# A change to a kernel

A Trainium2 kernel in raw Bass. Each change is traced through the code before it is run; then its result is given, and at the end why.

## The inputs

The reference program's inputs, by name, type and shape:

~~~text
x: float32 [4096, 128]
adj: int32 [4096, 4096]
L0_gnn_W_gcn: float32 [127, 127]
L0_gnn_W_att: float32 [128, 128]
L0_gnn_a_att: float32 [256, 1]
L0_ffn_Wg: float32 [128, 8]
L0_ffn_bg: float32 [8]
L0_ffn_W1: float32 [8, 128, 512]
L0_ffn_b1: float32 [8, 512]
L0_ffn_W2: float32 [8, 512, 128]
L0_ffn_b2: float32 [8, 128]
~~~

## The kernel

This version passes the check below. Parts that the changes do not touch are left out, as marked.

~~~python
from contextlib import ExitStack
import numpy as np
import concourse.bass as bass
from concourse import mybir
F32 = mybir.dt.float32
F32R = mybir.dt.float32r
BF16 = mybir.dt.bfloat16
I32 = mybir.dt.int32
U32 = mybir.dt.uint32
ALU = mybir.AluOpType
ACT = mybir.ActivationFunctionType
AX_X = mybir.AxisListType.X
P = 128
N = 4096
D = 128
NT = N // P
GB = 4
NB = NT // GB
DC = D - 1
G = D + 1
E = 8
H = 512
HK = H // P
TOP = 2
REGION = N + P
SLOTS = 72
SPARE = SLOTS - TOP * N // P
ROW = D + 2
LN_EPS = 1e-5
THETA_MIN = float(np.float32(1.0 + 1e-7))
CL = THETA_MIN ** 2 - 1.0
ROOT_CL = CL ** 0.5
NORM2_MIN = 1e-30
SPREAD_MAX = 50.0
LN_SCALE = 2.0 ** 36
HALF_LN_SCALE = 18.0 * float(np.log(2.0))
CH = NT // 4
FCH = 4
NP = 8
PJ = NT // NP
QW = GB * P
PW = PJ * QW
RAWS = 4
PIECES = NB * NP
AHEAD = NP + RAWS
ZERO_PIECES = NB - 1
PARTS = 2
PART = F32R
class Steps:
    def __init__(self, eng, sem, start=0):
        self.eng, self.sem, self.base, self.n = eng, sem, start, 0
    def value(self):
        return self.base + self.n
    def did(self, ins):
        ins.then_inc(self.sem, 1)
        self.n += 1
    def settle(self):
        self.eng.wait_ge(self.sem, self.base + self.n)
    def step(self, ins):
        self.did(ins)
        self.settle()
def gnn_moe_kernel(nc, x_rows, xT_in, adjT, wg_in, wgT_in, wa_in, waT_in, a2_in, gate_in, bg_in, w1_in, b1_in, w2_in, b2_in, out):
    disp = nc.dram_tensor("disp", [E * REGION + SPARE * P, ROW], F32).ap()
    unit = nc.dram_tensor("unit", [2 * ZERO_PIECES + 1, P, PW], I32).ap()
    planes = nc.dram_tensor("planes", [TOP * N + (E + SPARE) * P, D], F32).ap()
    with ExitStack() as ctx:
        def sb(name, shape, dt=F32):
            return ctx.enter_context(nc.sbuf_tensor(name, shape, dt))
        def sem(name):
            return ctx.enter_context(nc.semaphore(name))
        RAW, MASK, GS, SCR, XS = 0, 32768, 98304, 98304 + PARTS * NT * D * mybir.dt.size(PART), 0
        XS = SCR + 16640
        base = (nc.sbuf_base + 31) // 32 * 32
        arena = sb("arena", [P, (XS + NT * D * 4) // 4])
        def at(name, shape, dt, offset):
            return nc.alloc_sbuf_tensor_at(name, shape, dt, offset=base + offset)
        x = at("x", [P, NT, D], F32, XS)
        raw = at("raw", [P, RAWS, PW], I32, RAW)
        mask = at("mask", [P, NP, PW], PART, MASK)
        g = at("g", [P, PARTS, NT, D], PART, GS)
        xT = at("xT", [P, N], F32, GS)[:]
        gf = at("gf", [P, NT, D], F32, SCR)
# ... lines 83 to 100 left out
        grp = at("grp", [P, 5, P], F32, MASK + 16384)
        onesf, part_max, diag, row_max, h_sum = (grp[:, i, :] for i in range(5))
        gres = at("gres", [P, NT, D], F32, MASK + 32768)[:]
        unitz = at("unitz", [P, PW], I32, RAW)[:]
        unitd = at("unitd", [P, PJ, QW], I32, RAW + 8192)
        unitds = unitd[:].rearrange("p a i -> p (a i)")
        b1t = sb("b1t", [P, E * HK])
        b2b = sb("b2b", [P, E * D])
        spare = sb("spare", [P, SPARE, ROW])[:]
# ... lines 110 to 116 left out
        ident = sb("ident", [P, P])
# ... lines 118 to 128 left out
        nhalf = sb("nhalf", [P, 1])
# ... lines 130 to 137 left out
        vec = sb("vec", [P, 29, NT])
# ... lines 139 to 153 left out
        slot = sb("slot", [P, 2, TOP * GB], U32)
# ... lines 155 to 159 left out
        cnt = sb("cnt", [P, 5, E])
        cnti = sb("cnti", [P, 2, E], I32)
        yid = sb("yid", [P, 4], U32)
        carry = sb("carry", [P, 1])
        still = sb("still", [P, 6])
        cmpb = sb("cmpb", [P, SLOTS, E])[:]
        pad = sb("pad", [P, E, ROW])[:]
        ps = [ctx.enter_context(nc.psum_tensor(f"ps{i}", [P, 512], F32)) for i in range(8)]
# ... lines 168 to 170 left out
        s_adj = [sem(f"adj_in{i}") for i in range(RAWS)]
# ... lines 172 to 202 left out
        s_wr = sem("wide_rows_taken")
        s_wv = sem("wide_dve_steps")
        s_wu = sem("wide_identity")
        s_wk = sem("wide_first_masks")
        s_wuo = sem("wide_identity_out")
        s_ww = [sem(f"wide_window_in{k}") for k in range(RAWS)]
        s_gt = sem("g_tiles")
        s_gf = sem("g_full")
        s_gr = sem("g_rest")
        s_gp = [sem(f"g_part{k}") for k in range(PARTS)]
        s_mask = sem("mask_ready")
        s_at = sem("pieces_done")
        s_ev = sem("sums_evicted")
        s_po = sem("sums_turned")
        s_pf = sem("attention_taken")
# ... lines 218 to 271 left out
        block = ctx.enter_context(nc.Block())
        @block.sync
        def _(sp):
            def batch_rows(b, q):
                return adjT[bass.ds(GB * b, GB), :, PJ * P * q:PJ * P * (q + 1)].rearrange("k p n -> p k n")
            def piece(slot):
                return raw[:, slot, :].rearrange("p (k n) -> p k n", k=GB)
            sp.dma_start(waT[:], waT_in).then_inc(s_small, 16)
            sp.dma_start(a2[:], a2_in).then_inc(s_small, 16)
            sp.dma_start(wgT[0:DC, :], wgT_in).then_inc(s_small, 16)
            sp.dma_start(waq[0:DC, 0:D], wa_in).then_inc(s_small, 16)
            sp.dma_start(vraw[:, 0:DC], wg_in).then_inc(s_small, 16)
            for c in range(4):
                sp.dma_start(x[:, CH * c:CH * c + CH, :], x_rows[:, CH * c:CH * c + CH, :]).then_inc(s_x[c], 16)
                sp.dma_start(xT[:, 1024 * c:1024 * (c + 1)], xT_in[:, 1024 * c:1024 * (c + 1)]).then_inc(s_xT[c], 16)
            for n in range(RAWS):
                sp.dma_start(piece(n), batch_rows(0, n)).then_inc(s_adj[n], 16)
            sp.dma_start(gatew[:], gate_in).then_inc(s_gw, 16)
            sp.dma_start(bgb[:], bg_in.partition_broadcast(P)).then_inc(s_gw, 16)
            sp.dma_start(b1t[:], b1_in).then_inc(s_w, 16)
            sp.dma_start(b2b[:], b2_in.partition_broadcast(P)).then_inc(s_w, 16)
            for n in range(RAWS, AHEAD):
                sp.wait_ge(s_mask, n - RAWS + 1)
                sp.dma_start(piece(n % RAWS), batch_rows(n // NP, n % NP)).then_inc(s_adj[n % RAWS], 16)
            sp.wait_ge(s_flag, 1)
            wide = sp.value_load(flagi[0:1, 0:1], min_val=0, max_val=1)
            with sp.If(wide > 0):
                for k in range(RAWS):
                    sp.wait_ge(s_adj[k], 16 * (AHEAD // RAWS))
                with sp.Fori(0, NT) as t:
                    src = adjT[bass.ds(t, 1)].rearrange("a p n -> (a p) n")
                    sp.wait_ge(s_wr, t)
                    sp.dma_start(wide_adj, src).then_inc(s_wa, 16)
                sp.wait_ge(s_wu, 1)
                for n in range(2 * ZERO_PIECES + 1):
                    sp.dma_start(unit[n], unitds if n == ZERO_PIECES else unitz).then_inc(s_wuo, 16)
                sp.wait_ge(s_wuo, 16 * (2 * ZERO_PIECES + 1))
                for n in range(NP, AHEAD):
                    at_n = ZERO_PIECES + n // NP - n % NP
                    sp.dma_start(raw[:, n % RAWS, :], unit[at_n]).then_inc(s_ww[n % RAWS], 16)
                sp.wait_ge(s_wk, 1)
                for n in range(AHEAD, 2 * NP):
                    at_n = ZERO_PIECES + n // NP - n % NP
                    sp.wait_ge(s_mask, n - RAWS + 1)
                    sp.dma_start(raw[:, n % RAWS, :], unit[at_n]).then_inc(s_adj[n % RAWS], 16)
                with sp.Fori(2, NB) as b:
                    for q in range(NP):
                        src = unit[bass.ds(b + (ZERO_PIECES - q), 1)].rearrange("a p n -> (a p) n")
                        sp.wait_ge(s_mask, NP * b + (q - RAWS + 1))
                        sp.dma_start(raw[:, q % RAWS, :], src).then_inc(s_adj[q % RAWS], 16)
            with sp.Else():
                for n in range(AHEAD, 2 * NP):
                    sp.wait_ge(s_mask, n - RAWS + 1)
                    sp.dma_start(piece(n % RAWS), batch_rows(n // NP, n % NP)).then_inc(s_adj[n % RAWS], 16)
                with sp.Fori(2, NB) as b:
                    for q in range(NP):
                        src = batch_rows(b, q)
                        sp.wait_ge(s_mask, NP * b + (q - RAWS + 1))
                        sp.dma_start(piece(q % RAWS), src).then_inc(s_adj[q % RAWS], 16)
            sp.wait_ge(s_mask, PIECES - 2)
            sp.dma_start(w1, w1_in).then_inc(s_w, 16)
            sp.wait_ge(s_mask, PIECES)
            sp.dma_start(w2, w2_in).then_inc(s_w, 16)
            sp.wait_ge(s_pad, 1)
            for e in range(E):
                last = sp.value_load(padrow[0:1, e:e + 1], min_val=0, max_val=E * REGION - P)
                sp.dma_start(disp[bass.ds(last, P), :], pad[:, e, :]).then_inc(s_pd, 16)
            sp.wait_ge(s_spare, 16)
            sp.wait_ge(s_tab, 1)
            for i in range(2):
                sp.wait_ge(s_sc[i], 16 * TOP * GB * NB // 2)
            sp.wait_ge(s_pd, 16 * E)
            def load(s, j):
                rb = sp.value_load(tabi[0:1, 0, bass.ds(s, 1)], min_val=0, max_val=E * REGION + (SPARE - 1) * P)
                sp.dma_start(xs[:, j, :], disp[bass.ds(rb, P), :]).then_inc(s_xsw[j], 16)
            sp.wait_ge(s_at, PIECES)
            for s in range(8):
                load(s, s)
            with sp.Fori(1, SLOTS // 8) as o:
# ... lines 351 to 368 left out
        def _(pool):
            st = Steps(pool, s_pc)
            st.did(pool.memset(ident[:], 0.0))
            st.did(pool.memset(ones[:], 1.0))
            st.did(pool.memset(onesb[:], 1.0))
            st.did(pool.memset(nhalf[:], -HALF_LN_SCALE))
            st.did(pool.memset(hsum[:, D:G], float(N)))
            st.did(pool.memset(spare, 0.0))
            st.did(pool.memset(pad, 0.0))
            st.did(pool.iota(ia[:, 0:NT], pattern=[[P, NT]], base=0, channel_multiplier=1))
            st.settle()
            pool.affine_select(out=ident[:], in_=ident[:], compare_op=ALU.not_equal, fill=1.0,
                               base=0, pattern=[[-1, P]], channel_multiplier=1).then_inc(s_const, 1)
            st.did(pool.affine_select(out=ltri[:], in_=onesb[:], compare_op=ALU.is_gt, fill=0.0,
                                      base=0, pattern=[[1, P]], channel_multiplier=-1))
            st.did(pool.tensor_copy(tokid[:], ia[:, 0:NT]))
            st.settle()
            st.step(pool.iota(ia[:, 0:SLOTS], pattern=[[1, SLOTS]], base=0, channel_multiplier=0))
            st.did(pool.tensor_copy(slotno[:], ia[:, 0:SLOTS]))
            st.did(pool.tensor_copy(iota8[:], ia[:, 0:E]))
            st.settle()
            st.step(pool.iota(ia[:, 0:E], pattern=[[REGION, E]], base=0, channel_multiplier=0))
            st.did(pool.tensor_copy(region0[:], ia[:, 0:E]))
            st.did(pool.tensor_copy(run[:], ia[:, 0:E]))
            st.settle()
            st.step(pool.iota(ia[:, 0:SPARE], pattern=[[P, SPARE]], base=TOP * N + E * P, channel_multiplier=1))
            st.step(pool.tensor_copy(spare[:, :, D + 1], ia[:, 0:SPARE]))
            st.step(pool.iota(ia[:, 0:E], pattern=[[P, E]], base=TOP * N, channel_multiplier=1))
            pool.tensor_copy(pad[:, :, D + 1], ia[:, 0:E]).then_inc(s_const, 1)
            pool.wait_ge(s_const, 2)
            pool.dma_start(disp[E * REGION:, :].rearrange("(e p) r -> p e r", p=P), spare).then_inc(s_spare, 16)
            def pass_wait(i, done):
                pool.tensor_tensor(out=still[:, i:i + 1], in0=nhalf[:], in1=nhalf[:], op=ALU.add).then_inc(done, 1)
            with pool.Fori(0, NB // 2) as o:
                for par in range(2):
                    pool.wait_ge(s_sl, 2 * o + par + 1)
                    pass_wait(par, s_sp)
                    for c in range(TOP):
                        for k in range(GB):
                            i = c * GB + k
                            pool.indirect_dma_start(disp, bass.IndirectOffsetOnAxis(slot[:, par, i:i + 1], axis=0),
                                                    xrow[:, par, k, c, :], None).then_inc(s_sc[par], 16)
            with pool.Fori(0, SLOTS // 4) as o:
                for j in range(4):
                    s = 4 * o + j
                    pool.wait_ge(s_ys, s + 1)
                    pool.wait_ge(s_yi, s + 1)
                    pass_wait(2 + j, s_yp)
                    pool.indirect_dma_start(planes, bass.IndirectOffsetOnAxis(yid[:, j:j + 1], axis=0),
                                            ys[:, j, :], None).then_inc(s_yo[j], 16)
        @block.tensor
        def _(pe):
# ... lines 421 to 443 left out
            with pe.If(wide > 0):
# ... lines 445 to 448 left out
                with pe.Fori(0, NT) as t:
                    pe.wait_ge(s_wpm, t + 1)
                    pe.transpose(ps[0][:, 0:P], part_max, ident[:]).then_inc(s_wt, 1)
                    pe.wait_ge(s_wd, t + 1)
                    mmul(ps[1][:, 0:P], onesf, diag, start=True, stop=True).then_inc(s_wm, 1)
                    pe.wait_ge(s_wp, t + 2)
                    for j in range(NT):
                        m = mmul(ps[2][:, 0:D], ex_row[:, j * P:(j + 1) * P], gf[:, j, :], start=(j == 0), stop=(j == NT - 1))
                    m.then_inc(s_wo, 1)
            def attend_piece(b, q, par, parts=range(PARTS), wait_sums=True):
                pe.wait_ge(s_mask, NP * b + q + 1)
                if q == 0 and wait_sums:
                    pe.wait_ge(s_ev, b - 1)
                edges = mask[:, q, :].rearrange("p (k a i) -> p a k i", k=GB, a=PJ)
                for a in range(PJ):
                    for k in parts:
                        m = mmul(ps[par][:], g[:, k, PJ * q + a, :], edges[:, a],
                                 start=(q == 0 and a == 0 and k == 0), stop=(q == NP - 1 and a == PJ - 1 and k == PARTS - 1))
                if PARTS - 1 in parts:
                    m.then_inc(s_at, 1)
            def attend_first():
                for k in range(PARTS):
                    for q in range(NP):
                        if q % 2 == 0:
                            pe.wait_ge(s_gp[k], q // 2 + 1)
                        attend_piece(0, q, 0, (k,), False)
            def rows_of_sums(b, par):
                pe.wait_ge(s_ev, b + 1)
                if not (isinstance(b, int) and b < 1):
                    pe.wait_ge(s_pf, b)
                for k in range(GB):
                    m = mmul(ps[2 + k // 2][:, k % 2 * G:k % 2 * G + G], oT[:, par, k * P:(k + 1) * P], wpost[:],
                             start=True, stop=True)
                m.then_inc(s_po, 1)
            def sum_x():
                for t in range(NT):
                    m = mmul(ps[5][0:1, 0:D], vec[:, 15, t:t + 1], x[:, t, :], start=(t == 0), stop=(t == NT - 1))
                m.then_inc(s_u, 1)
            def spread_u():
                pe.wait_ge(s_ub, 1)
                mmul(ps[5][:, 128:256], ty[0:1, 1, :], ones[0:1, :], start=True, stop=True).then_inc(s_hp, 1)
# ... lines 490 to 492 left out
            def turn(b, par):
                pe.wait_ge(s_xl, b + 1)
                for k in range(GB):
                    m = pe.transpose(ps[4][:, k * P:(k + 1) * P], xrow[:, par, k, 0, 0:D], ident[:])
                m.then_inc(s_tt, 1)
            def gate(b):
                pe.wait_ge(s_ttc, b + 1)
                for k in range(GB):
                    m = mmul(ps[5][:, k * E:(k + 1) * E], xlT[:, k * P:(k + 1) * P], gatew[:], start=True, stop=True)
                m.then_inc(s_lg, 1)
            def places(b):
                pe.wait_ge(s_m, b + 1)
                for k in range(GB):
                    for i in range(k + 1):
                        mmul(ps[6][:, k * E:(k + 1) * E], (ltri if i == k else onesb)[:], both[:, i * E:(i + 1) * E],
                             start=(i == 0), stop=(i == k))
                for i in range(GB):
                    m = mmul(ps[6][:, GB * E:GB * E + E], onesb[:], both[:, i * E:(i + 1) * E],
                             start=(i == 0), stop=(i == GB - 1))
                m.then_inc(s_pr, 1)
            def batch(b, par, route=True):
                attend_piece(b, 0, par, wait_sums=not (isinstance(b, int) and b < 2))
                rows_of_sums(b - 1, 1 - par)
                if route:
                    turn(b - 3, 1 - par)
                attend_piece(b, 1, par)
                attend_piece(b, 2, par)
                if route:
                    gate(b - 3)
                attend_piece(b, 3, par)
                attend_piece(b, 4, par)
                attend_piece(b, 5, par)
                if route:
                    places(b - 3)
                attend_piece(b, 6, par)
                attend_piece(b, 7, par)
            attend_first()
            sum_x()
            spread_u()
# ... lines 532 to 588 left out
        def _(act):
            act.preload_act_table_set("natural_log_exp_and_others")
            st = Steps(act, s_as)
            def root(o, v):
                return ((o, v, ACT.Ln, dict(scale=LN_SCALE)), (o, o, ACT.Exp, dict(scale=0.5, bias=nhalf[:])))
            def functions(st, ready, n, done, *ops):
                act.wait_ge(ready, n)
                for i, (o, a, f, kw) in enumerate(ops):
                    ins = act.activation(o, a, f, **kw)
                    if i < len(ops) - 1:
                        st.step(ins)
                    else:
                        ins.then_inc(done, 1)
# ... lines 602 to 615 left out
            functions(st, s_va, 5, s_av, (vec[:, 20, :], vec[:, 9, :], ACT.Exp, {}))
            functions(st, s_va, 6, s_av, (vec[:, 14, :], vec[:, 14, :], ACT.Ln, {}))
            functions(st, s_va, 7, s_av, (vec[:, 23, :], vec[:, 22, :], ACT.Exp, dict(bias=mm[:, 6:7])))
            act.wait_ge(s_flag, 1)
            wide = act.value_load(flagi[0:1, 0:1], min_val=0, max_val=1)
            with act.If(wide > 0):
                with act.Fori(0, NT) as t:
                    act.wait_ge(s_wx, t + 1)
                    act.activation(ex_row, sc_row, ACT.Exp).then_inc(s_we, 1)
            for c in range(4):
                cs = slice(CH * c, CH * c + CH)
                act.wait_ge(s_gf, c + 1)
                act.activation(g[:, 0, cs, :], gf[:, cs, :], ACT.Copy).then_inc(s_gp[0], 1)
            def evict(b, par):
                act.wait_ge(s_at, NP * b + NP)
                act.activation(oT[:, par, :], ps[par][:], ACT.Copy).then_inc(s_ev, 1)
            def copy_turned(b):
                act.wait_ge(s_tt, b + 1)
                act.activation(xlT[:], ps[4][:], ACT.Copy).then_inc(s_ttc, 1)
            def gate_exp(b):
                act.wait_ge(s_dl, b + 1)
# ... lines 637 to 677 left out
            BAS, BCS = 10, 7
# ... lines 679 to 691 left out
            def batch(b, par, exp=True, route=True):
                lst, est = log_steps(b - 1), exp_steps(b - 2)
                evict(b - 1, 1 - par)
                if exp:
                    exp_norm(b - 2, est)
                if route:
                    copy_turned(b - 3)
                elu_exp(b - 1, 1 - par, lst)
                if exp:
                    square_x1(b - 2, par, est)
                square_y(b - 1)
                if route:
                    gate_exp(b - 3)
                log_roots(b - 1, lst)
                if exp:
                    deviation(b - 2, est)
                log_theta(b - 1)
                if exp:
                    normalise(b - 2, par)
                    assert est.n == BCS, est.n
                sigmoid(b - 1, 1 - par, lst)
                assert lst.n == BAS, lst.n
# ... lines 714 to 779 left out
        def _(v):
            st = Steps(v, s_vs)
            TT, TS, STT = v.tensor_tensor, v.tensor_scalar, v.scalar_tensor_tensor
# ... lines 783 to 802 left out
            def make_mask(b, q, first=False):
                v.wait_ge(s_adj[q % RAWS], 16 * (NP // RAWS) * b + 16 * (q // RAWS + 1))
                if not first:
                    v.wait_ge(s_at, NP * b + (q - NP + 1))
                TS(mask[:, q, :], raw[:, q % RAWS, :], 0, None, ALU.is_gt).then_inc(s_mask, 1)
            EV, OD = D // 2, DC - D // 2
            for c in range(4):
# ... lines 810 to 881 left out
            st.step(v.reduce_max(mm[0:2, 2:3], ps[4][0:2, 0:P], AX_X))
            TS(mm[0:2, 4:6], ident[0:2, 0:2], mm[0:2, 2:3], None, ALU.mult).then_inc(s_md, 1)
            make_mask(0, 5, True)
            v.wait_ge(s_mb, 2)
            TS(mm[:, 6:7], ps[4][:, 128:129], -1.0, None, ALU.mult).then_inc(s_va, 1)
            st.step(v.tensor_copy(mm[:, 7:8], ps[4][:, 129:130]))
            st.step(TT(mm[:, 7:8], mm[:, 7:8], mm[:, 6:7], ALU.subtract))
            TS(flagi[:], mm[:, 7:8], SPREAD_MAX, None, ALU.is_gt).then_inc(s_flag, 1)
            make_mask(0, 6, True)
            make_mask(0, 7, True)
            v.wait_ge(s_av, 7)
            st.step(TT(vec[:, 24, :], vec[:, 15, :], vec[:, 23, :], ALU.mult))
            st.step(TT(vec[:, 10, :], vec[:, 24, :], vec[:, 11, :], ALU.mult))
            def wide_softmax():
                st = Steps(v, s_wv)
                st.step(TT(vec[:, 28, :], vec[:, 15, :], vec[:, 11, :], ALU.mult))
                for t in range(NT):
                    st.did(TS(gf[:, t, :], x[:, t, :], vec[:, 15, t:t + 1], vec[:, 28, t:t + 1], ALU.mult, ALU.add))
                st.settle()
                st.did(TS(gf[:, :, 0], vec[:, 15, :], 0.0, 1.0, ALU.mult, ALU.add))
                st.step(v.tensor_scalar(vec[:, 22, :], vec[:, 22, :], ps[4][:, 129:130], 1.0, ALU.add, ALU.add))
                for k in range(RAWS):
                    v.wait_ge(s_adj[k], 16 * (AHEAD // RAWS))
                st.step(TS(onesf, ident[:], 0.0, 1.0, ALU.mult, ALU.add))
                v.tensor_copy(mm[:, 7:8], mm[:, 6:7]).then_inc(s_wp, 1)
                v.wait_ge(s_wo, 1)
                st.step(v.tensor_copy(tk[:, 0, 0:D], ps[3][:, 0:D]))
                logits = vec[:, 22, :].unsqueeze(2).to_broadcast([P, NT, P])
                scores = sc_row.rearrange("p (j i) -> p j i", i=P)
                with v.Fori(0, NT) as t:
                    loop = Steps(v, s_wv, st.n + WIDE * t)
                    v.wait_ge(s_wa, 16 * t + 16)
                    loop.step(TS(sc_row, wide_adj, 0, None, ALU.is_gt))
                    loop.step(TT(scores, scores, logits, ALU.mult))
                    v.reduce_max(part_max, sc_row.rearrange("p (j i) -> p i j", i=P), AX_X).then_inc(s_wpm, 1)
                    v.wait_ge(s_wt, t + 1)
                    loop.step(v.reduce_max(ta[:, 0, 0:1], ps[0][:, 0:P], AX_X))
                    TS(diag, ident[:], ta[:, 0, 0:1], None, ALU.mult).then_inc(s_wd, 1)
                    v.wait_ge(s_wm, t + 1)
                    loop.step(v.tensor_copy(row_max, ps[1][:, 0:P]))
                    loop.step(TT(scores, scores, row_max.unsqueeze(1).to_broadcast([P, NT, P]), ALU.subtract))
                    TS(sc_row, sc_row, 0.0, None, ALU.min).then_inc(s_wx, 1)
                    v.wait_ge(s_we, t + 1)
                    loop.step(TS(sc_row, wide_adj, 0, None, ALU.is_gt))
                    TT(ex_row, ex_row, sc_row, ALU.mult).then_inc(s_wp, 1)
                    v.wait_ge(s_wo, t + 2)
                    loop.step(v.tensor_copy(tk[:, 1, 0:D], ps[2][:, 0:D]))
                    loop.step(TS(ta[:, 0, 1:2], tk[:, 1, 0:1], 0.0, None, ALU.is_equal))
                    loop.step(STT(out=tk[:, 1, 0:D], in0=tk[:, 0, 0:D], scalar=ta[:, 0, 1:2], in1=tk[:, 1, 0:D],
                                  op0=ALU.mult, op1=ALU.add))
                    loop.step(v.reciprocal(ta[:, 0, 2:3], tk[:, 1, 0:1]))
                    TS(gres[:, bass.ds(t, 1), :], tk[:, 1:2, 0:D], ta[:, 0, 2:3], None, ALU.mult).then_inc(s_wr, 1)
                    assert loop.n <= WIDE
                v.wait_ge(s_wr, NT)
                end = Steps(v, s_wv, st.n + WIDE * NT)
                for t in range(NT):
                    v.tensor_copy(gf[:, t, :], gres[:, t, :]).then_inc(s_gt, 1)
                v.wait_ge(s_gt, NT)
                end.did(TS(vec[:, 23, :], vec[:, 23, :], 0.0, 1.0, ALU.mult, ALU.add))
                end.did(v.memset(unitz, 0))
                end.step(v.memset(unitds, 0))
                for a in range(PJ):
                    end.did(v.tensor_copy(unitd[:, a, a * P:(a + 1) * P], ident[:]))
                end.settle()
                end.did(TS(mask[:, 0, :], unitds, 0, None, ALU.is_gt))
                for q in range(1, NP):
                    end.did(TS(mask[:, q, :], unitz, 0, None, ALU.is_gt))
                v.wait_ge(s_wv, end.base + end.n)
                TS(carry[:], nhalf[:], 0.0, None, ALU.add).then_inc(s_wu, 1)
                for k in range(RAWS):
                    v.wait_ge(s_ww[k], 16)
                TS(carry[:], nhalf[:], 0.0, None, ALU.add).then_inc(s_wk, 1)
            WIDE = 10
            wide = v.value_load(flagi[0:1, 0:1], min_val=0, max_val=1)
            with v.If(wide > 0):
                wide_softmax()
            with v.Else():
                for t in range(NT):
                    TS(gf[:, t, :], x[:, t, :], vec[:, 24, t:t + 1], vec[:, 10, t:t + 1], ALU.mult, ALU.add).then_inc(s_gt, 1)
            for c in range(4):
                cs = slice(CH * c, CH * c + CH)
                v.wait_ge(s_gt, CH * c + CH)
                v.tensor_copy(gf[:, cs, 0], vec[:, 23, cs]).then_inc(s_gf, 1)
            for c in range(4):
                cs = slice(CH * c, CH * c + CH)
                v.wait_ge(s_gf, c + 1)
                v.wait_ge(s_gp[0], c + 1)
                TT(g[:, 1, cs, :], gf[:, cs, :], g[:, 0, cs, :], ALU.subtract).then_inc(s_gp[1], 1)
            def take(b):
                if not (isinstance(b, int) and b == 0):
                    v.wait_ge(s_e2, b)
                v.wait_ge(s_po, b + 1)
                v.tensor_copy(tk[:, 0:2, :].rearrange("p k g -> p (k g)"), ps[2][:, 0:2 * G]).then_inc(s_tk, 1)
                v.tensor_copy(tk[:, 2:4, :].rearrange("p k g -> p (k g)"), ps[3][:, 0:2 * G]).then_inc(s_pf, 1)
            def divide(b, st):
                v.wait_ge(s_tk, b + 1)
                v.wait_ge(s_pf, b + 1)
                st.step(TS(alone[:], tk[:, :, D:G], 0.0, None, ALU.is_equal))
                TS(carry[:], nhalf[:], 0.0, None, ALU.add)
                st.step(v.copy_predicated(tk[:], alone[:].to_broadcast([P, GB, G]),
                                          hsum[:].unsqueeze(1).to_broadcast([P, GB, G])))
                v.reciprocal(bv[:, 28, :], tk[:, :, D]).then_inc(s_e1, 1)
            def elu(b, par):
                v.wait_ge(s_e2, b + 1)
                STT(out=ty[:], in0=te[:, par], scalar=-1.0, in1=ta[:], op0=ALU.add, op1=ALU.add).then_inc(s_y1, 1)
# ... lines 987 to 1003 left out
            def exp_root(b, st):
                v.wait_ge(s_rc, 2 * b + 1)
                v.wait_ge(s_rca, 2 * b + 1)
                st.step(v.reciprocal(bt[:, 3, :], bv[:, 11, :]))
                st.step(STT(out=bt[:, 3, :], in0=bv[:, 10, :], scalar=0.5, in1=bt[:, 3, :], op0=ALU.mult, op1=ALU.mult))
                STT(out=bv[:, 11, :], in0=bv[:, 11, :], scalar=0.5, in1=bt[:, 3, :], op0=ALU.mult, op1=ALU.add).then_inc(s_rc, 1)
                v.wait_ge(s_rc, 2 * b + 2)
                st.step(v.reciprocal(bv[:, 15, :], bv[:, 11, :]))
            def residual(b, par, st):
                v.wait_ge(s_rca, 2 * b + 2)
                st.step(v.reciprocal(bv[:, 13, :], bv[:, 12, :]))
                st.step(TT(bv[:, 16, :], bv[:, 12, :], bv[:, 13, :], ALU.subtract))
                st.did(TT(bv[:, 14, :], bv[:, 12, :], bv[:, 13, :], ALU.add))
                st.step(STT(out=bv[:, 15, :], in0=bv[:, 16, :], scalar=0.5, in1=bv[:, 15, :], op0=ALU.mult, op1=ALU.mult))
                if not (isinstance(b, int) and b < 2):
                    v.wait_ge(s_xl, b - 1)
                for k in range(GB):
                    st.did(STT(out=x1[:, par, k:k + 1, 1:D], in0=te[:, par, k:k + 1, 1:D], scalar=bv[:, 15, k:k + 1],
                               in1=x[:, bass.ds(GB * b + k, 1), 1:D], op0=ALU.mult, op1=ALU.add))
                first = x[:, bass.ds(GB * b, GB), 0:1].rearrange("p t a -> p (t a)")
                STT(out=x1[:, par, :, 0], in0=bv[:, 14, :], scalar=0.5, in1=first, op0=ALU.mult, op1=ALU.add).then_inc(s_x1, 1)
# ... lines 1025 to 1035 left out
            def copy_turned(b):
                v.wait_ge(s_tt, b + 1)
                v.tensor_copy(xlT[:], ps[4][:]).then_inc(s_ttc, 1)
# ... lines 1039 to 1075 left out
            EA, EB, EC, CHO, PL = 2, 6, 15, 17, 4
            def elu_steps(b):
                return Steps(v, s_ea, EA * b)
# ... lines 1079 to 1086 left out
            def batch(b, par, exp=True, route=True):
                lst, est, cst = log_steps(b - 1), exp_steps(b - 2), choice_steps(b - 3)
                make_mask(b, 0)
                if exp:
                    exp_bound(b - 2)
                make_mask(b, 1)
                if exp:
                    exp_root(b - 2, est)
                take(b - 1)
                divide(b - 1, elu_steps(b - 1))
                make_mask(b, 2)
                make_mask(b, 3)
                if exp:
                    residual(b - 2, par, est)
                elu(b - 1, 1 - par)
                make_mask(b, 4)
                make_mask(b, 5)
                if route:
                    choice1(b - 3, 1 - par, cst)
                if exp:
                    variance(b - 2)
                log_bounds(b - 1, lst)
                if route:
                    choice2(b - 3, 1 - par, cst)
                if exp:
                    norm_scale(b - 2, par, est)
                log_roots(b - 1, lst)
                make_mask(b, 6)
                log_scale(b - 1)
                make_mask(b, 7)
                if route:
                    place(b - 3, 1 - par, place_steps(b - 3))
                assert lst.n == EB and (not exp or est.n == EC) and (not route or cst.n == CHO)
# ... lines 1120 to 1232 left out
def kernel(**inputs):
# ... lines 1234 to 1258 left out
    args = [nc.dram_tensor(f"in_{k}", v.shape, mybir.dt.from_np(v.dtype), kind="ExternalInput").ap() for k, v in arrays.items()]
    out = nc.dram_tensor("out", (N, D), F32, kind="ExternalOutput").ap()
# ... lines 1261 to 1264 left out
~~~

## The check

Each version is built for the chip and then run in the instruction-level simulator with its race detector on. The run must end, and the outputs must be finite and agree with the reference within bounds. A version can fail by a data race, a semaphore race, a deadlock, NaN or inf, wrong values, a read of memory that it has not written, or a refusal by the build. The simulator fills memory that was never written with NaN and refuses most reads of bytes that still belong to an earlier tile. The race detector takes semaphore waits and drains, with what follows from them, as order. Queue order serves between TensorE's matmuls and transposes, except in the row-tile case below; on another engine it does not order a compute instruction's write after an earlier compute instruction's read, whatever the distance. It also counts as data races, when nothing orders them, two engines on one PSUM bank and 32-partition quadrant, reads included; two matmuls from different row tiles of one tiling mode into one bank and quadrant; and two Pool instructions in which different Q7 cores both read or both write the same 16 partitions, the cores being counted from each operand's start partition. A wait on an engine's compute instruction covers its earlier compute instructions. Most reads of SBUF or PSUM bytes last written under another tensor's name are refused, padding included.

## Change 1, to the kernel above

~~~diff
--- before.py
+++ after.py
@@ -36,14 +36,16 @@
 HALF_LN_SCALE = 18.0 * float(np.log(2.0))
 CH = NT // 4
 FCH = 4
-NP = 8
-PJ = NT // NP
+HALF = NT // 2
+PW = HALF * P
+NP = 2 * GB
 QW = GB * P
-PW = PJ * QW
 RAWS = 4
 PIECES = NB * NP
 AHEAD = NP + RAWS
-ZERO_PIECES = NB - 1
+GCH = 4
+NGC = NT // GCH
+UNIT_AT = NT - 1
 PARTS = 2
 PART = F32R
 class Steps:
@@ -61,7 +63,7 @@
         self.settle()
 def gnn_moe_kernel(nc, x_rows, xT_in, adjT, wg_in, wgT_in, wa_in, waT_in, a2_in, gate_in, bg_in, w1_in, b1_in, w2_in, b2_in, out):
     disp = nc.dram_tensor("disp", [E * REGION + SPARE * P, ROW], F32).ap()
-    unit = nc.dram_tensor("unit", [2 * ZERO_PIECES + 1, P, PW], I32).ap()
+    unit = nc.dram_tensor("unit", [P, 2 * NT * P], I32).ap()
     planes = nc.dram_tensor("planes", [TOP * N + (E + SPARE) * P, D], F32).ap()
     with ExitStack() as ctx:
         def sb(name, shape, dt=F32):
@@ -101,9 +103,8 @@
         grp = at("grp", [P, 5, P], F32, MASK + 16384)
         onesf, part_max, diag, row_max, h_sum = (grp[:, i, :] for i in range(5))
         gres = at("gres", [P, NT, D], F32, MASK + 32768)[:]
-        unitz = at("unitz", [P, PW], I32, RAW)[:]
-        unitd = at("unitd", [P, PJ, QW], I32, RAW + 8192)
-        unitds = unitd[:].rearrange("p a i -> p (a i)")
+        unitz = at("unitz", [P, NT * P], I32, RAW)[:]
+        unitd = at("unitd", [P, P], I32, RAW + 16384)[:]
         b1t = sb("b1t", [P, E * HK])
         b2b = sb("b2b", [P, E * D])
         spare = sb("spare", [P, SPARE, ROW])[:]
@@ -206,12 +207,13 @@
         s_wk = sem("wide_first_masks")
         s_wuo = sem("wide_identity_out")
         s_ww = [sem(f"wide_window_in{k}") for k in range(RAWS)]
-        s_gt = sem("g_tiles")
-        s_gf = sem("g_full")
-        s_gr = sem("g_rest")
+        s_gt = sem("g_dve_tiles")
+        s_gu = sem("g_act_tiles")
+        s_gs = sem("g_scale_ready")
+        s_ge0 = sem("g_first_column")
         s_gp = [sem(f"g_part{k}") for k in range(PARTS)]
         s_mask = sem("mask_ready")
-        s_at = sem("pieces_done")
+        s_at = sem("halves_done")
         s_ev = sem("sums_evicted")
         s_po = sem("sums_turned")
         s_pf = sem("attention_taken")
@@ -272,10 +274,9 @@
         block = ctx.enter_context(nc.Block())
         @block.sync
         def _(sp):
-            def batch_rows(b, q):
-                return adjT[bass.ds(GB * b, GB), :, PJ * P * q:PJ * P * (q + 1)].rearrange("k p n -> p k n")
-            def piece(slot):
-                return raw[:, slot, :].rearrange("p (k n) -> p k n", k=GB)
+            def piece(n):
+                b, h, k = n // NP, n % NP // GB, n % GB
+                return adjT[GB * b + k, :, PW * h:PW * (h + 1)]
             sp.dma_start(waT[:], waT_in).then_inc(s_small, 16)
             sp.dma_start(a2[:], a2_in).then_inc(s_small, 16)
             sp.dma_start(wgT[0:DC, :], wgT_in).then_inc(s_small, 16)
@@ -285,14 +286,14 @@
                 sp.dma_start(x[:, CH * c:CH * c + CH, :], x_rows[:, CH * c:CH * c + CH, :]).then_inc(s_x[c], 16)
                 sp.dma_start(xT[:, 1024 * c:1024 * (c + 1)], xT_in[:, 1024 * c:1024 * (c + 1)]).then_inc(s_xT[c], 16)
             for n in range(RAWS):
-                sp.dma_start(piece(n), batch_rows(0, n)).then_inc(s_adj[n], 16)
+                sp.dma_start(raw[:, n, :], piece(n)).then_inc(s_adj[n], 16)
+            for n in range(RAWS, AHEAD):
+                sp.wait_ge(s_mask, n - RAWS + 1)
+                sp.dma_start(raw[:, n % RAWS, :], piece(n)).then_inc(s_adj[n % RAWS], 16)
             sp.dma_start(gatew[:], gate_in).then_inc(s_gw, 16)
             sp.dma_start(bgb[:], bg_in.partition_broadcast(P)).then_inc(s_gw, 16)
             sp.dma_start(b1t[:], b1_in).then_inc(s_w, 16)
             sp.dma_start(b2b[:], b2_in.partition_broadcast(P)).then_inc(s_w, 16)
-            for n in range(RAWS, AHEAD):
-                sp.wait_ge(s_mask, n - RAWS + 1)
-                sp.dma_start(piece(n % RAWS), batch_rows(n // NP, n % NP)).then_inc(s_adj[n % RAWS], 16)
             sp.wait_ge(s_flag, 1)
             wide = sp.value_load(flagi[0:1, 0:1], min_val=0, max_val=1)
             with sp.If(wide > 0):
@@ -302,32 +303,30 @@
                     src = adjT[bass.ds(t, 1)].rearrange("a p n -> (a p) n")
                     sp.wait_ge(s_wr, t)
                     sp.dma_start(wide_adj, src).then_inc(s_wa, 16)
+                def window(n):
+                    b, h, k = n // NP, n % NP // GB, n % GB
+                    first = UNIT_AT + HALF * h - (GB * b + k)
+                    return unit[:, first * P:first * P + PW]
                 sp.wait_ge(s_wu, 1)
-                for n in range(2 * ZERO_PIECES + 1):
-                    sp.dma_start(unit[n], unitds if n == ZERO_PIECES else unitz).then_inc(s_wuo, 16)
-                sp.wait_ge(s_wuo, 16 * (2 * ZERO_PIECES + 1))
+                sp.dma_start(unit[:, 0:UNIT_AT * P], unitz[:, 0:UNIT_AT * P]).then_inc(s_wuo, 16)
+                sp.dma_start(unit[:, UNIT_AT * P:NT * P], unitd).then_inc(s_wuo, 16)
+                sp.dma_start(unit[:, NT * P:2 * NT * P], unitz).then_inc(s_wuo, 16)
+                sp.wait_ge(s_wuo, 16 * 3)
                 for n in range(NP, AHEAD):
-                    at_n = ZERO_PIECES + n // NP - n % NP
-                    sp.dma_start(raw[:, n % RAWS, :], unit[at_n]).then_inc(s_ww[n % RAWS], 16)
+                    sp.dma_start(raw[:, n % RAWS, :], window(n)).then_inc(s_ww[n % RAWS], 16)
                 sp.wait_ge(s_wk, 1)
-                for n in range(AHEAD, 2 * NP):
-                    at_n = ZERO_PIECES + n // NP - n % NP
+                for n in range(AHEAD, PIECES):
                     sp.wait_ge(s_mask, n - RAWS + 1)
-                    sp.dma_start(raw[:, n % RAWS, :], unit[at_n]).then_inc(s_adj[n % RAWS], 16)
-                with sp.Fori(2, NB) as b:
-                    for q in range(NP):
-                        src = unit[bass.ds(b + (ZERO_PIECES - q), 1)].rearrange("a p n -> (a p) n")
-                        sp.wait_ge(s_mask, NP * b + (q - RAWS + 1))
-                        sp.dma_start(raw[:, q % RAWS, :], src).then_inc(s_adj[q % RAWS], 16)
+                    sp.dma_start(raw[:, n % RAWS, :], window(n)).then_inc(s_adj[n % RAWS], 16)
             with sp.Else():
                 for n in range(AHEAD, 2 * NP):
                     sp.wait_ge(s_mask, n - RAWS + 1)
-                    sp.dma_start(piece(n % RAWS), batch_rows(n // NP, n % NP)).then_inc(s_adj[n % RAWS], 16)
+                    sp.dma_start(raw[:, n % RAWS, :], piece(n)).then_inc(s_adj[n % RAWS], 16)
                 with sp.Fori(2, NB) as b:
                     for q in range(NP):
-                        src = batch_rows(b, q)
+                        src = adjT[bass.ds(GB * b + q % GB, 1), :, q // GB * PW:(q // GB + 1) * PW].rearrange("a p n -> (a p) n")
                         sp.wait_ge(s_mask, NP * b + (q - RAWS + 1))
-                        sp.dma_start(piece(q % RAWS), src).then_inc(s_adj[q % RAWS], 16)
+                        sp.dma_start(raw[:, q % RAWS, :], src).then_inc(s_adj[q % RAWS], 16)
             sp.wait_ge(s_mask, PIECES - 2)
             sp.dma_start(w1, w1_in).then_inc(s_w, 16)
             sp.wait_ge(s_mask, PIECES)
@@ -344,7 +343,7 @@
             def load(s, j):
                 rb = sp.value_load(tabi[0:1, 0, bass.ds(s, 1)], min_val=0, max_val=E * REGION + (SPARE - 1) * P)
                 sp.dma_start(xs[:, j, :], disp[bass.ds(rb, P), :]).then_inc(s_xsw[j], 16)
-            sp.wait_ge(s_at, PIECES)
+            sp.wait_ge(s_at, 2 * NB)
             for s in range(8):
                 load(s, s)
             with sp.Fori(1, SLOTS // 8) as o:
@@ -455,23 +454,29 @@
                     for j in range(NT):
                         m = mmul(ps[2][:, 0:D], ex_row[:, j * P:(j + 1) * P], gf[:, j, :], start=(j == 0), stop=(j == NT - 1))
                     m.then_inc(s_wo, 1)
-            def attend_piece(b, q, par, parts=range(PARTS), wait_sums=True):
-                pe.wait_ge(s_mask, NP * b + q + 1)
-                if q == 0 and wait_sums:
-                    pe.wait_ge(s_ev, b - 1)
-                edges = mask[:, q, :].rearrange("p (k a i) -> p a k i", k=GB, a=PJ)
-                for a in range(PJ):
-                    for k in parts:
-                        m = mmul(ps[par][:], g[:, k, PJ * q + a, :], edges[:, a],
-                                 start=(q == 0 and a == 0 and k == 0), stop=(q == NP - 1 and a == PJ - 1 and k == PARTS - 1))
-                if PARTS - 1 in parts:
+            def attend(b, h, par, first, last, wait_sums=False):
+                edges = mask[:, GB * h:GB * (h + 1), :].rearrange("p k (a i) -> p a k i", a=HALF)
+                if first == 0:
+                    pe.wait_ge(s_mask, NP * b + GB * (h + 1))
+                    if wait_sums:
+                        pe.wait_ge(s_ev, b - 1)
+                for a in range(first, last):
+                    for k in range(PARTS):
+                        m = mmul(ps[par][:], g[:, k, HALF * h + a, :], edges[:, a],
+                                 start=(h == 0 and a == 0 and k == 0), stop=(h == 1 and a == HALF - 1 and k == PARTS - 1))
+                if last == HALF:
                     m.then_inc(s_at, 1)
             def attend_first():
-                for k in range(PARTS):
-                    for q in range(NP):
-                        if q % 2 == 0:
-                            pe.wait_ge(s_gp[k], q // 2 + 1)
-                        attend_piece(0, q, 0, (k,), False)
+                for h in range(2):
+                    edges = mask[:, GB * h:GB * (h + 1), :].rearrange("p k (a i) -> p a k i", a=HALF)
+                    pe.wait_ge(s_mask, GB * (h + 1))
+                    for c in range(HALF // GCH):
+                        for k in range(PARTS):
+                            pe.wait_ge(s_gp[k], HALF // GCH * h + c + 1)
+                            for a in range(GCH * c, GCH * (c + 1)):
+                                m = mmul(ps[0][:], g[:, k, HALF * h + a, :], edges[:, a],
+                                         start=(h == 0 and a == 0 and k == 0), stop=(h == 1 and a == HALF - 1 and k == PARTS - 1))
+                    m.then_inc(s_at, 1)
             def rows_of_sums(b, par):
                 pe.wait_ge(s_ev, b + 1)
                 if not (isinstance(b, int) and b < 1):
@@ -511,21 +516,19 @@
                              start=(i == 0), stop=(i == GB - 1))
                 m.then_inc(s_pr, 1)
             def batch(b, par, route=True):
-                attend_piece(b, 0, par, wait_sums=not (isinstance(b, int) and b < 2))
+                Q = HALF // 4
+                attend(b, 0, par, 0, Q, wait_sums=not (isinstance(b, int) and b < 2))
                 rows_of_sums(b - 1, 1 - par)
                 if route:
                     turn(b - 3, 1 - par)
-                attend_piece(b, 1, par)
-                attend_piece(b, 2, par)
+                attend(b, 0, par, Q, 3 * Q)
                 if route:
                     gate(b - 3)
-                attend_piece(b, 3, par)
-                attend_piece(b, 4, par)
-                attend_piece(b, 5, par)
+                attend(b, 0, par, 3 * Q, HALF)
+                attend(b, 1, par, 0, 2 * Q)
                 if route:
                     places(b - 3)
-                attend_piece(b, 6, par)
-                attend_piece(b, 7, par)
+                attend(b, 1, par, 2 * Q, HALF)
             attend_first()
             sum_x()
             spread_u()
@@ -616,18 +619,32 @@
             functions(st, s_va, 5, s_av, (vec[:, 20, :], vec[:, 9, :], ACT.Exp, {}))
             functions(st, s_va, 6, s_av, (vec[:, 14, :], vec[:, 14, :], ACT.Ln, {}))
             functions(st, s_va, 7, s_av, (vec[:, 23, :], vec[:, 22, :], ACT.Exp, dict(bias=mm[:, 6:7])))
+            def split_g(source):
+                for c in range(NGC):
+                    cs = slice(GCH * c, GCH * (c + 1))
+                    if c % 2 == 0:
+                        if c + 1 < NGC:
+                            for t in range(GCH * (c + 1), GCH * (c + 2)):
+                                source(t).then_inc(s_gu, 1)
+                        act.wait_ge(s_ge0, 1)
+                        act.wait_ge(s_gt, GCH * (c // 2 + 1))
+                    else:
+                        act.wait_ge(s_gu, GCH * (c // 2 + 1))
+                    act.activation(g[:, 0, cs, :], gf[:, cs, :], ACT.Copy).then_inc(s_gp[0], 1)
             act.wait_ge(s_flag, 1)
             wide = act.value_load(flagi[0:1, 0:1], min_val=0, max_val=1)
             with act.If(wide > 0):
                 with act.Fori(0, NT) as t:
                     act.wait_ge(s_wx, t + 1)
                     act.activation(ex_row, sc_row, ACT.Exp).then_inc(s_we, 1)
-            for c in range(4):
-                cs = slice(CH * c, CH * c + CH)
-                act.wait_ge(s_gf, c + 1)
-                act.activation(g[:, 0, cs, :], gf[:, cs, :], ACT.Copy).then_inc(s_gp[0], 1)
+                act.wait_ge(s_wr, NT)
+                split_g(lambda t: act.activation(gf[:, t, 1:D], gres[:, t, 1:D], ACT.Copy))
+            with act.Else():
+                act.wait_ge(s_gs, 1)
+                split_g(lambda t: act.activation(gf[:, t, 1:D], x[:, t, 1:D], ACT.Identity,
+                                                 scale=vec[:, 24, t:t + 1], bias=vec[:, 10, t:t + 1]))
             def evict(b, par):
-                act.wait_ge(s_at, NP * b + NP)
+                act.wait_ge(s_at, 2 * b + 2)
                 act.activation(oT[:, par, :], ps[par][:], ACT.Copy).then_inc(s_ev, 1)
             def copy_turned(b):
                 act.wait_ge(s_tt, b + 1)
@@ -803,7 +820,7 @@
             def make_mask(b, q, first=False):
                 v.wait_ge(s_adj[q % RAWS], 16 * (NP // RAWS) * b + 16 * (q // RAWS + 1))
                 if not first:
-                    v.wait_ge(s_at, NP * b + (q - NP + 1))
+                    v.wait_ge(s_at, 2 * b + (q // GB - 1))
                 TS(mask[:, q, :], raw[:, q % RAWS, :], 0, None, ALU.is_gt).then_inc(s_mask, 1)
             EV, OD = D // 2, DC - D // 2
             for c in range(4):
@@ -887,11 +904,9 @@
             st.step(v.tensor_copy(mm[:, 7:8], ps[4][:, 129:130]))
             st.step(TT(mm[:, 7:8], mm[:, 7:8], mm[:, 6:7], ALU.subtract))
             TS(flagi[:], mm[:, 7:8], SPREAD_MAX, None, ALU.is_gt).then_inc(s_flag, 1)
-            make_mask(0, 6, True)
-            make_mask(0, 7, True)
             v.wait_ge(s_av, 7)
             st.step(TT(vec[:, 24, :], vec[:, 15, :], vec[:, 23, :], ALU.mult))
-            st.step(TT(vec[:, 10, :], vec[:, 24, :], vec[:, 11, :], ALU.mult))
+            TT(vec[:, 10, :], vec[:, 24, :], vec[:, 11, :], ALU.mult).then_inc(s_gs, 1)
             def wide_softmax():
                 st = Steps(v, s_wv)
                 st.step(TT(vec[:, 28, :], vec[:, 15, :], vec[:, 11, :], ALU.mult))
@@ -934,39 +949,57 @@
                     assert loop.n <= WIDE
                 v.wait_ge(s_wr, NT)
                 end = Steps(v, s_wv, st.n + WIDE * NT)
-                for t in range(NT):
-                    v.tensor_copy(gf[:, t, :], gres[:, t, :]).then_inc(s_gt, 1)
-                v.wait_ge(s_gt, NT)
                 end.did(TS(vec[:, 23, :], vec[:, 23, :], 0.0, 1.0, ALU.mult, ALU.add))
                 end.did(v.memset(unitz, 0))
-                end.step(v.memset(unitds, 0))
-                for a in range(PJ):
-                    end.did(v.tensor_copy(unitd[:, a, a * P:(a + 1) * P], ident[:]))
+                end.did(v.tensor_copy(unitd, ident[:]))
                 end.settle()
-                end.did(TS(mask[:, 0, :], unitds, 0, None, ALU.is_gt))
-                for q in range(1, NP):
-                    end.did(TS(mask[:, q, :], unitz, 0, None, ALU.is_gt))
-                v.wait_ge(s_wv, end.base + end.n)
+                for k in range(GB):
+                    end.did(TS(mask[:, k, :], unitz[:, 0:PW], 0, None, ALU.is_gt))
+                end.settle()
+                for k in range(GB):
+                    end.did(TS(mask[:, k, k * P:(k + 1) * P], unitd, 0, None, ALU.is_gt))
+                end.settle()
                 TS(carry[:], nhalf[:], 0.0, None, ALU.add).then_inc(s_wu, 1)
                 for k in range(RAWS):
                     v.wait_ge(s_ww[k], 16)
+                v.wait_ge(s_wuo, 16 * 3)
                 TS(carry[:], nhalf[:], 0.0, None, ALU.add).then_inc(s_wk, 1)
+            def split_g(source, first_masks):
+                v.tensor_copy(gf[:, :, 0], vec[:, 23, :]).then_inc(s_ge0, 1)
+                def rows(c):
+                    for t in range(GCH * c, GCH * (c + 1)):
+                        source(t).then_inc(s_gt, 1)
+                def low(c):
+                    cs = slice(GCH * c, GCH * (c + 1))
+                    if c % 2 == 0:
+                        v.wait_ge(s_gt, GCH * (c // 2 + 1))
+                    else:
+                        v.wait_ge(s_gu, GCH * (c // 2 + 1))
+                    v.wait_ge(s_ge0, 1)
+                    v.wait_ge(s_gp[0], c + 1)
+                    TT(g[:, 1, cs, :], gf[:, cs, :], g[:, 0, cs, :], ALU.subtract).then_inc(s_gp[1], 1)
+                rows(0)
+                rows(2)
+                low(0)
+                rows(4)
+                low(1)
+                first_masks(6)
+                low(2)
+                rows(6)
+                low(3)
+                first_masks(7)
+                for c in range(4, NGC):
+                    low(c)
             WIDE = 10
             wide = v.value_load(flagi[0:1, 0:1], min_val=0, max_val=1)
             with v.If(wide > 0):
                 wide_softmax()
+                split_g(lambda t: v.tensor_copy(gf[:, t, 1:D], gres[:, t, 1:D]),
+                        lambda q: TS(mask[:, q, :], unitz[:, 0:PW], 0, None, ALU.is_gt).then_inc(s_mask, 1))
             with v.Else():
-                for t in range(NT):
-                    TS(gf[:, t, :], x[:, t, :], vec[:, 24, t:t + 1], vec[:, 10, t:t + 1], ALU.mult, ALU.add).then_inc(s_gt, 1)
-            for c in range(4):
-                cs = slice(CH * c, CH * c + CH)
-                v.wait_ge(s_gt, CH * c + CH)
-                v.tensor_copy(gf[:, cs, 0], vec[:, 23, cs]).then_inc(s_gf, 1)
-            for c in range(4):
-                cs = slice(CH * c, CH * c + CH)
-                v.wait_ge(s_gf, c + 1)
-                v.wait_ge(s_gp[0], c + 1)
-                TT(g[:, 1, cs, :], gf[:, cs, :], g[:, 0, cs, :], ALU.subtract).then_inc(s_gp[1], 1)
+                v.wait_ge(s_gs, 1)
+                split_g(lambda t: TS(gf[:, t, 1:D], x[:, t, 1:D], vec[:, 24, t:t + 1], vec[:, 10, t:t + 1], ALU.mult, ALU.add),
+                        lambda q: make_mask(0, q, True))
             def take(b):
                 if not (isinstance(b, int) and b == 0):
                     v.wait_ge(s_e2, b)
~~~

### Trace

1. The diff, in order.
- Constants: HALF=16, PW=16·128=2048 (was 4·512=2048), NP=8, GCH=4, NGC=8, UNIT_AT=31; PJ and ZERO_PIECES go. RAWS=4, PIECES=64 and AHEAD=12 keep their values.
- `unit` becomes [128, 8192] I32 in DRAM; `unitz` is [P, 4096] at RAW, `unitd` is [P, P] at RAW+16384.
- Semaphores: s_gf and s_gr go; s_gu, s_gs and s_ge0 arrive; s_at now counts halves.
- sync: a piece is one destination tile by half the sources; the loop to AHEAD moves before gatew and the biases; the wide windows are rewritten; the load gate becomes `s_at` >= 16.
- tensor: `attend` replaces `attend_piece`, with one mask wait per half; `attend_first` and `batch` are reshaped.
- scalar: `split_g` makes odd chunks of gf and copies g part 0; evict waits `2 * b + 2`.
- vector: make_mask's s_at wait changes; masks 6 and 7 of batch 0 move into `split_g`; the wide ending is rewritten.

2. Layout. raw is 4·2048·4 = 32768 bytes, ending at MASK; mask is 8·8192 = 65536 bytes, ending at 98304 = GS. unitz covers 0..16384 and unitd 16384..16896, both inside raw. No SBUF growth in these arrays.

3. Piece geometry. n=0 gives b=0, h=0, k=0; n=5 gives h=1, k=1; n=11 gives b=1, h=0, k=3. The loop form uses `GB * b + q % GB` and `q // GB * PW`, the same mapping. In `edges`, mask slots 4h..4h+3 viewed as "p k (a i) -> p a k i" give [P, 4, 128] per a, 512 columns, one bank. Source index `HALF * h + a` matches the half. Dim 0 remains the partition.

4. The s_adj count. Slot q%4 receives two pieces per batch, so `16 * 2 * b + 16 * (q // 4 + 1)` still names piece 8b+q. For q=6, b=0 the wait is s_adj[2] >= 32; piece 6 was issued once s_mask >= 3. This holds.

5. make_mask's reuse wait, `2 * b + (q // GB - 1)`. For b=1, q=0: s_at >= 1, half 0 of batch 0. For q=4: s_at >= 2, half 1 of batch 0. For b=7, q=7: 14. Each names exactly the half that read the slots being overwritten. evict(b) at 2b+2 names the end of batch b, and 2·NB=16 the last half.

6. Narrow path of split_g. DVE writes column 0 (s_ge0), rows(0) and rows(2), so s_gt=8. ACT, after s_gs, writes tiles 4..7 (s_gu=4), waits s_gt >= 4, and copies chunk 0; chunk 1 waits s_gu >= 4; chunk 2 makes tiles 12..15 and waits s_gt >= 8. Chunk 4 needs 12, given by rows(4) after low(0); chunk 6 needs 16, given by rows(6) after low(2). low(1) needs s_gp[0] >= 2, low(2) needs 3, neither depending on later DVE work. ACT writes columns 1:D and DVE column 0, so those writes are disjoint. Identity with `[P,1]` scale and bias is an ACT form that the Trainium skill describes, and identity is filler in every table set. No cycle here.

7. Does attend_first start? It waits s_mask >= 4, then s_gp[0] and s_gp[1] chunk by chunk, then s_mask >= 8. The eighth mask is first_masks(7), after low(3). low(3) needs only ACT. Before that, sync waits s_mask >= 7 for n=10 and >= 8 for n=11; these are met by the same two masks. So batch 0 completes with s_at=2, and s_mask=8 unless the vector engine has gone on.

8. The new mask wait in batch b. Tensor runs `attend(b, 0, par, 0, Q, ...)` first, and with first == 0 it executes `pe.wait_ge(s_mask, NP * b + GB * (h + 1))`, which for h=0 is 8b+4. Only afterwards comes `rows_of_sums(b - 1, 1 - par)`, whose last matmul does `m.then_inc(s_po, 1)`. The old attend_piece(b, 0) waited only for 8b+1. Can the vector engine produce four masks before it needs s_po?

9. Vector's batch is not in the diff. Its printed order is `make_mask(b, 0)`, exp_bound if exp, `make_mask(b, 1)`, exp_root if exp, `take(b - 1)`, `divide(...)`, `make_mask(b, 2)`, `make_mask(b, 3)`. take(b) contains `v.wait_ge(s_po, b + 1)`, so take(b-1) waits s_po >= b.

10. Numbers for b=1. Vector: make_mask(1, 0) waits s_at >= 1, make_mask(1, 1) the same; s_mask becomes 10. take(0) skips s_e2 and waits s_po >= 1. Tensor: after attend_first and the short sum_x and spread_u, batch 1 waits s_mask >= 12. s_po's first increment comes from rows_of_sums(0), after that wait. Masks 11 and 12 come after take(0). Tensor waits on vector and vector on tensor.

11. Could another instruction break the ring? s_mask is incremented by make_mask, and in the wide path by first_masks, both on the vector engine. s_po is incremented in rows_of_sums alone in the printed lines. Each engine has one instruction stream, so neither stream passes its blocked wait. The calls that open and close the batch loop are left out, but for any batch b run through both printed bodies the same holds: 8b+2 masks against 8b+4 needed. For a middle b=4: s_mask=34, wanted 36; s_po=3, wanted 4. For b=7: 58 against 60. The ring does not depend on timing.

12. Does the ring reach sync and scalar? scalar's evict(0) finishes on s_at >= 2, but elu_exp follows take and divide, so ACT drains and stops. Sync stops too: piece 14 needs s_mask >= 11, which never comes. The run cannot end.

13. Wide path, if the flag is set: sync must pass n=10, which waits s_mask >= 7, before it reaches s_flag. Vector made masks up to (0, 5) before the flag, and mask 6 now comes in split_g, after wide_softmax. wide_softmax waits `s_adj[k] >= 48` for every k, and slot 2's third piece is n=10. That is a second ring, met earlier on that path. Its ending also rewrites mask slots 0..3 only, while gres at MASK+32768 lies on slots 4 and 5, which attend_first's half 1 reads; the deadlock prevents that fault from being reached.

14. Weighing: the chunk hand-over and the piece indexing close. The coarser mask wait in tensor's batch, set against vector's unchanged order, forms a cycle on every schedule of the narrow path; the wide path has its own cycle before that. Both end in instructions waiting for ever, so the forecast is a deadlock, with the first at batch 1 in the ordinary run.

Verdict before the run: it deadlocks (chance of passing: 3 in 100).

### Result

The version deadlocked.

~~~text
DeadlockException: Deadlock detected!
simulate(): machine quiescent with 55 timeline(s) still parked — deadlock:
  core 0 I-1235: parked on SemWait { wait: SyncWait { sync_type: semaphore, id: 159, ant_name: Some("mask_ready"), wait_mode: sem_ge_imm, wait_value: Some(12), wait_reg: None }, receive_overhead_ns: 29 }
  core 0 I-2415: parked on SemWait { wait: SyncWait { sync_type: semaphore, id: 165, ant_name: Some("elu_operand"), wait_mode: sem_ge_imm, wait_value: Some(1), wait_reg: None }, receive_overhead_ns: 8 }
~~~

## Trying a fix

Step 10 found the ring: I-1235 wants `mask_ready` 12 at batch 1; I-2415's `elu_operand` 1 starves behind `take(0)`. Four masks must precede `take`. Step 13's wide faults need shorter `AHEAD` and later zeros in slots 4, 5; `first_masks` also reads `unitz` after windows overwrite it.

~~~diff
--- before.py
+++ after.py
@@ -43,5 +43,5 @@
 RAWS = 4
 PIECES = NB * NP
-AHEAD = NP + RAWS
+AHEAD = NP + RAWS - 2
 GCH = 4
 NGC = NT // GCH
@@ -299,5 +299,5 @@
             with sp.If(wide > 0):
                 for k in range(RAWS):
-                    sp.wait_ge(s_adj[k], 16 * (AHEAD // RAWS))
+                    sp.wait_ge(s_adj[k], 16 * ((AHEAD + RAWS - 1 - k) // RAWS))
                 with sp.Fori(0, NT) as t:
                     src = adjT[bass.ds(t, 1)].rearrange("a p n -> (a p) n")
@@ -917,5 +917,5 @@
                 st.step(v.tensor_scalar(vec[:, 22, :], vec[:, 22, :], ps[4][:, 129:130], 1.0, ALU.add, ALU.add))
                 for k in range(RAWS):
-                    v.wait_ge(s_adj[k], 16 * (AHEAD // RAWS))
+                    v.wait_ge(s_adj[k], 16 * ((AHEAD + RAWS - 1 - k) // RAWS))
                 st.step(TS(onesf, ident[:], 0.0, 1.0, ALU.mult, ALU.add))
                 v.tensor_copy(mm[:, 7:8], mm[:, 6:7]).then_inc(s_wp, 1)
@@ -954,5 +954,5 @@
                 end.did(v.tensor_copy(unitd, ident[:]))
                 end.settle()
-                for k in range(GB):
+                for k in (*range(GB), NP - 2, NP - 1):
                     end.did(TS(mask[:, k, :], unitz[:, 0:PW], 0, None, ALU.is_gt))
                 end.settle()
@@ -961,6 +961,6 @@
                 end.settle()
                 TS(carry[:], nhalf[:], 0.0, None, ALU.add).then_inc(s_wu, 1)
-                for k in range(RAWS):
-                    v.wait_ge(s_ww[k], 16)
+                for n in range(NP, AHEAD):
+                    v.wait_ge(s_ww[n % RAWS], 16)
                 v.wait_ge(s_wuo, 16 * 3)
                 TS(carry[:], nhalf[:], 0.0, None, ALU.add).then_inc(s_wk, 1)
@@ -991,4 +991,12 @@
                 for c in range(4, NGC):
                     low(c)
+            def zero_mask(q):
+                if q == NP - 1:
+                    v.wait_ge(s_gt, NT // 2)
+                    v.wait_ge(s_gu, NT // 2)
+                    v.wait_ge(s_mask, NP - 1)
+                    for k in (GB, GB + 1):
+                        TS(mask[:, k, :], mask[:, NP - 2, :], 0, None, ALU.is_gt)
+                TS(mask[:, q, :], mask[:, 2 * NP - 3 - q, :], 0, None, ALU.is_gt).then_inc(s_mask, 1)
             WIDE = 10
             wide = v.value_load(flagi[0:1, 0:1], min_val=0, max_val=1)
@@ -996,5 +1004,5 @@
                 wide_softmax()
                 split_g(lambda t: v.tensor_copy(gf[:, t, 1:D], gres[:, t, 1:D]),
-                        lambda q: TS(mask[:, q, :], unitz[:, 0:PW], 0, None, ALU.is_gt).then_inc(s_mask, 1))
+                        zero_mask)
             with v.Else():
                 v.wait_ge(s_gs, 1)
@@ -1126,8 +1134,8 @@
                 if exp:
                     exp_root(b - 2, est)
+                make_mask(b, 2)
+                make_mask(b, 3)
                 take(b - 1)
                 divide(b - 1, elu_steps(b - 1))
-                make_mask(b, 2)
-                make_mask(b, 3)
                 if exp:
                     residual(b - 2, par, est)
~~~

With masks 2 and 3 before `take`, `s_mask` reaches 8b+4 without `s_po`. Ten early pieces need only `s_mask` 6, so sync reaches the flag; the drains count 48, 48, 32, 32. The last wide mask increment now follows all `gres` reads. New risks are the F32R mask copies, a left-out use of `AHEAD`, and orders hidden in left-out lines. The printed counts close, so a pass is more likely than not. Chance of passing: 77 in 100.

The patched version passed the check.

The pass bears out the mask order; no run tested the wide hunks alone, nor was the patched version run on a chip. The patch cures the ring. "Four masks must precede `take`" is too strong: tensor's `rows_of_sums` could instead move ahead of `attend(b, 0, ...)`. Placing `elu_operand` "behind `take(0)`" guesses at left-out lines. Given up: pieces 10 and 11 requested before the flag.

## Why change 1 failed

The rule comes from the code: each engine has one instruction stream and blocks on its wait, so two streams that each wait for what the other issues later never move. The vector order also stood in the passing kernel. There `attend_piece(b, 0, ...)` asked for `NP * b + q + 1`, 9 at b=1, and vector makes ten masks before `take(0)` waits, so tensor could reach rows_of_sums.

A chip would hang too; the hang page of the Trainium skill names unsatisfiable semaphore waits as a usual cause.

The trace in hindsight. The deadlock forecast was right. Steps 8 to 10 decided it, and they hold. Step 12's account of elu_exp rests on a left-out body; the parked "elu_operand" wait fits it.

Step 13's wide faults never showed in a message, since the run reported batch 1's wait. The patched version removes both in the code: sync needs six masks before the flag, and slots 4 and 5 are zeroed after the `gres` reads and before the eighth mask increment, for which half 1 waits. The trace missed a third wide fault, which the try names: `first_masks` reads `unitz` after the windows have overwritten its bytes. `zero_mask` reads zeroed mask slots instead. The pass alone does not show that the wide branch was taken.

To carry over. When a consumer's wait is coarsened from one piece to a group, count how many pieces the producer issues before it first waits for something that the consumer issues only after the coarsened wait, and compare this with the new threshold in every batch, starting with the first.
